# A change to a kernel

A Trainium2 kernel in Tile for eight cores. Each change is traced through the code before it is run; then its result is given, and at the end why.

## The reference

~~~python
import numpy as np
import jax
import jax.numpy as jnp
def _softmax(x, axis=-1):
    return jax.nn.softmax(x, axis=axis)
def _gelu(x):
    return jax.nn.gelu(x, approximate=True)
def _silu(x):
    return jax.nn.silu(x)
def _sigmoid(x):
    return jax.nn.sigmoid(x)
def _layernorm(x, axis=-1, eps=1e-05):
    m = jnp.mean(x, axis=axis, keepdims=True)
    v = jnp.var(x, axis=axis, keepdims=True)
    return (x - m) / jnp.sqrt(v + eps)
def _scatter_add(tgt, idx, src, axis=0):
    return tgt.at[idx].add(src)
def _segment_sum(src, seg, n):
    return jax.ops.segment_sum(src, seg, n)
kernel_name = 'mk_seq_postln_d1_jaxref_r4_962933'
def setup_float32(seed: int=0):
    np.random.seed(seed)
    _w = jnp.asarray
    def _L0_attn_setup():
        import jax, jax.numpy as jnp
        import numpy as np
        H = 16
        def _kernel(x, gamma, beta):
            mean = x.mean(axis=-1, keepdims=True)
            std = jnp.std(x, axis=-1, ddof=1, keepdims=True)
            xn = (x - mean) / (std + 1e-06)
            return jnp.square(gamma * xn + beta)
        key = jax.random.key(0)
        ks = jax.random.split(key, 9)
        B, T, C = (2, 512, 256)
        x = jax.random.normal(ks[0], (B, T, C), jnp.float32)
        Wqkv = jax.random.normal(ks[1], (C, 3 * C), jnp.float32) * 0.02
        bqkv = jnp.zeros((3 * C,), jnp.float32)
        gamma_q = jax.random.uniform(ks[2], (C,), jnp.float32)
        beta_q = jax.random.uniform(ks[3], (C,), jnp.float32)
        gamma_k = jax.random.uniform(ks[4], (C,), jnp.float32)
        beta_k = jax.random.uniform(ks[5], (C,), jnp.float32)
        Wo = jax.random.normal(ks[6], (C, C), jnp.float32) * 0.02
        bo = jnp.zeros((C,), jnp.float32)
        return {'x': x, 'Wqkv': Wqkv, 'bqkv': bqkv, 'gamma_q': gamma_q, 'beta_q': beta_q, 'gamma_k': gamma_k, 'beta_k': beta_k, 'Wo': Wo, 'bo': bo}
    _L0_attn_in = _L0_attn_setup()
    def _L0_ffn_setup():
        import jax, jax.numpy as jnp
        import numpy as np
        H = 256
        I = 512
        E = 8
        TOP_K = 2
        NUM_SHARED = 1
        key = jax.random.key(0)
        ks = jax.random.split(key, 9)
        s = 0.02
        x = jax.random.normal(ks[0], (2, 512, H), dtype=jnp.float32)
        sg_w = jax.random.normal(ks[1], (I, H), dtype=jnp.float32) * s
        su_w = jax.random.normal(ks[2], (I, H), dtype=jnp.float32) * s
        sd_w = jax.random.normal(ks[3], (H, I), dtype=jnp.float32) * s
        router_w = jax.random.normal(ks[4], (E, H), dtype=jnp.float32) * s
        routing_bias = jnp.zeros((E,), dtype=jnp.float32)
        wg = jax.random.normal(ks[5], (E, I, H), dtype=jnp.float32) * s
        wu = jax.random.normal(ks[6], (E, I, H), dtype=jnp.float32) * s
        wd = jax.random.normal(ks[7], (E, H, I), dtype=jnp.float32) * s
        return {'x': x, 'sg_w': sg_w, 'su_w': su_w, 'sd_w': sd_w, 'router_w': router_w, 'routing_bias': routing_bias, 'wg': wg, 'wu': wu, 'wd': wd}
    _L0_ffn_in = _L0_ffn_setup()
    _d = {'L0_attn_x': _L0_attn_in['x'], 'L0_attn_Wqkv': _L0_attn_in['Wqkv'], 'L0_attn_bqkv': _L0_attn_in['bqkv'], 'L0_attn_gamma_q': _L0_attn_in['gamma_q'], 'L0_attn_beta_q': _L0_attn_in['beta_q'], 'L0_attn_gamma_k': _L0_attn_in['gamma_k'], 'L0_attn_beta_k': _L0_attn_in['beta_k'], 'L0_attn_Wo': _L0_attn_in['Wo'], 'L0_attn_bo': _L0_attn_in['bo'], 'L0_ffn_sg_w': _L0_ffn_in['sg_w'], 'L0_ffn_su_w': _L0_ffn_in['su_w'], 'L0_ffn_sd_w': _L0_ffn_in['sd_w'], 'L0_ffn_router_w': _L0_ffn_in['router_w'], 'L0_ffn_routing_bias': _L0_ffn_in['routing_bias'], 'L0_ffn_wg': _L0_ffn_in['wg'], 'L0_ffn_wu': _L0_ffn_in['wu'], 'L0_ffn_wd': _L0_ffn_in['wd']}
    _x0 = _d['L0_attn_x']
    _d['L0_attn_x'] = jax.random.normal(jax.random.fold_in(jax.random.key(0), 1), (1, 4096, 256), dtype=_x0.dtype)
    del _x0
    return _d
def reference_float32(L0_attn_x, L0_attn_Wqkv, L0_attn_bqkv, L0_attn_gamma_q, L0_attn_beta_q, L0_attn_gamma_k, L0_attn_beta_k, L0_attn_Wo, L0_attn_bo, L0_ffn_sg_w, L0_ffn_su_w, L0_ffn_sd_w, L0_ffn_router_w, L0_ffn_routing_bias, L0_ffn_wg, L0_ffn_wu, L0_ffn_wd):
    def _L0_attn_ref(x, Wqkv, bqkv, gamma_q, beta_q, gamma_k, beta_k, Wo, bo):
        import jax, jax.numpy as jnp
        import numpy as np
        H = 16
        def _kernel(x, gamma, beta):
            mean = x.mean(axis=-1, keepdims=True)
            std = jnp.std(x, axis=-1, ddof=1, keepdims=True)
            xn = (x - mean) / (std + 1e-06)
            return jnp.square(gamma * xn + beta)
        B, T, C = x.shape
        D = C // H
        qkv = x @ Wqkv + bqkv
        q, k, v = jnp.split(qkv, 3, axis=2)
        kerq = _kernel(q, gamma_q, beta_q)
        kerk = _kernel(k, gamma_k, beta_k)
        kerq = kerq.reshape(B, T, H, D).transpose(0, 2, 1, 3)
        kerk = kerk.reshape(B, T, H, D).transpose(0, 2, 1, 3)
        vh = v.reshape(B, T, H, D).transpose(0, 2, 1, 3)
        kv = jnp.cumsum(jnp.einsum('bhtf,bhtg->bhtfg', kerk, vh), axis=2)
        out = jnp.einsum('bhtf,bhtfg->bhtg', kerq, kv)
        Z = 1.0 / (jnp.einsum('bhtf,bhtf->bht', kerq, jnp.cumsum(kerk, axis=2)) + 1e-06)
        out = out * Z[..., None]
        out = out.transpose(0, 2, 1, 3).reshape(B, T, C)
        return out @ Wo + bo
    def _L0_ffn_ref(x, sg_w, su_w, sd_w, router_w, routing_bias, wg, wu, wd):
        import jax, jax.numpy as jnp
        import numpy as np
        H = 256
        I = 512
        E = 8
        TOP_K = 2
        NUM_SHARED = 1
        orig_shape = x.shape
        xt = x.reshape(-1, H)
        T = xt.shape[0]
        shared = jax.nn.silu(xt @ sg_w.T) * (xt @ su_w.T) @ sd_w.T
        shared = shared / NUM_SHARED
        logits = xt @ router_w.T + routing_bias
        probs = jax.nn.sigmoid(logits)
        topk_p, topk_idx = jax.lax.top_k(probs, TOP_K)
        topk_p = topk_p / jnp.sum(topk_p, axis=-1, keepdims=True)
        w = jnp.zeros((T, E), dtype=xt.dtype)
        w = w.at[jnp.arange(T)[:, None], topk_idx].add(topk_p)
        g = jnp.einsum('th,eih->tei', xt, wg)
        u = jnp.einsum('th,eih->tei', xt, wu)
        h = jax.nn.silu(g) * u
        y = jnp.einsum('tei,ehi->teh', h, wd)
        routed = jnp.einsum('te,teh->th', w, y)
        return (shared + routed).reshape(orig_shape)
    x = L0_attn_x
    x = _layernorm(x + _L0_attn_ref(x, L0_attn_Wqkv, L0_attn_bqkv, L0_attn_gamma_q, L0_attn_beta_q, L0_attn_gamma_k, L0_attn_beta_k, L0_attn_Wo, L0_attn_bo), axis=-1)
    x = _layernorm(x + _L0_ffn_ref(x, L0_ffn_sg_w, L0_ffn_su_w, L0_ffn_sd_w, L0_ffn_router_w, L0_ffn_routing_bias, L0_ffn_wg, L0_ffn_wu, L0_ffn_wd), axis=-1)
    return x
_drawn_inputs = setup_float32
def setup_float32(seed=0):
    import zlib
    import numpy as np
    out = dict(_drawn_inputs(seed))
    spreads = {'L0_attn_bqkv': (0.0, 0.1), 'L0_attn_bo': (0.0, 0.1), 'L0_ffn_routing_bias': (0.0, 0.8)}
    factors = {'L0_attn_Wqkv': 8.0,
     'L0_attn_gamma_q': 8.0,
     'L0_attn_beta_q': 8.0,
     'L0_attn_gamma_k': 8.0,
     'L0_attn_beta_k': 8.0,
     'L0_ffn_router_w': 3.941,
     'L0_ffn_wg': 3.388,
     'L0_ffn_wu': 3.346,
     'L0_ffn_wd': 3.349,
     'L0_ffn_sg_w': 2.846,
     'L0_ffn_su_w': 2.678,
     'L0_ffn_sd_w': 2.689}
    for name, (base, spread) in spreads.items():
        noise = np.random.default_rng([zlib.crc32(name.encode()), seed]).standard_normal(out[name].shape)
        drawn = base * np.exp(spread * noise) if base else spread * noise
        out[name] = jnp.asarray(drawn.astype(out[name].dtype))
    for name, factor in factors.items():
        out[name] = (out[name] * factor).astype(out[name].dtype)
    return out
def setup_inputs():
    return {k: jnp.asarray(v).astype(jnp.bfloat16) for k, v in setup_float32(0).items()}
def reference(**inputs):
    out = reference_float32(**{k: v.astype(jnp.float32) for k, v in inputs.items()})
    return jax.tree.map(lambda v: v.astype(jnp.bfloat16), out)
~~~

## The kernel

This version passes the check below. Parts that the changes do not touch are left out, as marked.

~~~python
import ml_dtypes
import numpy as np
import concourse.bass as bass
import concourse.tile as tile
from concourse import libnrt, mybir
from concourse.dve_ops import TENSOR_MUL_SAT
BF = mybir.dt.bfloat16
F32 = mybir.dt.float32
ACTF = mybir.ActivationFunctionType
OP = mybir.AluOpType
RANKS = ("core_a", "core_b", "hbm")
P = 128
NT = 4
# ... lines 14 to 28 left out
def _const_table():
# ... lines 30 to 32 left out
    cols["ident"] = (p == m)
    cols["causal"] = (p <= m)
    cols["strict"] = (p < m)
    cols["ones"] = np.ones((P, P))
# ... lines 37 to 40 left out
    for k, v in cols.items():
        offs[k] = (at, v.shape[1])
        at += v.shape[1]
        parts.append(np.asarray(v, np.float32))
# ... lines 45 to 50 left out
def kernel(tc: tile.TileContext, ins: dict, outs: list) -> None:
# ... lines 52 to 86 left out
    V, S, T, GP = nc.vector, nc.scalar, nc.tensor, nc.gpsimd
    def values(eng, ap, lo_, hi_):
        _, v = nc.values_load_multi_w_load_instructions(
            ap,
            engines=[eng.engine],
            min_val=lo_,
            max_val=hi_,
            skip_runtime_bounds_check_because="a sum of 512 one-hot rows, floored where it is an extent",
        )
        return v
    ones = {}
    for eng, k in ((T, "pe"), (S, "act"), (V, "dve")):
        o1, o2 = eng.alloc_register(name=k + "_one"), eng.alloc_register(name=k + "_two")
        eng.reg_mov(o1, 1)
        eng.reg_mov(o2, 2)
        ones[k] = (o1, o2)
    import contextlib
    with contextlib.ExitStack() as st:
        cst = st.enter_context(tc.sbuf_pool(name="cst", bufs=1))
        xep = st.enter_context(tc.sbuf_pool(name="xep", bufs=8))
        wk = st.enter_context(tc.sbuf_pool(name="wk", bufs=2))
        psum = st.enter_context(tc.psum_pool(name="psum", bufs=1))
        def bank(i, shape, dt, name):
            return psum.tile(shape, dt, name=name, tag="bank%d" % i, offset=2048 * i)
        def ct(shape, dt, name):
            return cst.tile(shape, dt, name=name)
# ... lines 113 to 116 left out
        bo = ct([P, 256], BF, "bo")
        warm = ct([P, 512], BF, "warm")
        V.memset(warm[:], 0.0)
        V.memset(bq[:], 0.0)
        V.memset(bo[:], 0.0)
        eps = ct([P, 1], F32, "eps")
        V.memset(eps[:], 1e-5)
        vaug = ct([P, NT, H, G], BF, "vaug")
# ... lines 125 to 137 stand in the diff
        nc.scalar.dma_start(out=C[:, 0:P], in_=ctab[:, 0:P])
        nc.sync.dma_start(out=wqkv[:], in_=wv)
        nc.scalar.dma_start(out=bq[0:1, :], in_=ins["L0_attn_bqkv"][:].unsqueeze(0))
        nc.scalar.dma_start(out=C[:, P:], in_=ctab[:, P:])
        wgn = ct([P, 4, 256], BF, "wgn")
        wun = ct([P, 4, 256], BF, "wun")
        wdn = ct([P, 2, 512], BF, "wdn")
        sgu = ct([P, 256], BF, "sgu")
# ... lines 146 to 150 left out
        for j, m in ((1, "k"), (0, "q")):
            for i, n in enumerate(["gamma", "beta"]):
# ... lines 153 to 164 left out
        nc.sync.dma_start(out=bo[0:1, :], in_=ins["L0_attn_bo"][:].unsqueeze(0))
# ... lines 166 to 170 left out
        nc.sync.dma_start(out=rm[:], in_=rtab[bass.ds(pid * P, P), :])
        i8s = ct([P, 36], F32, "i8s")
        nc.sync.dma_start(out=i8s[:], in_=i8[:, :])
        iota8, blk8, tok, late = i8s[:, 0:8], i8s[:, 16:24], i8s[:, 24:28], i8s[:, 28:36]
        ios = ct([P, 288], FH, "ios")
        nc.sync.dma_start(out=ios[:], in_=io[:, :])
        io128, ifold, io32 = ios[:, 0:128], ios[:, 128:256], ios[:, 256:288]
        idf = ct([P, P], F32, "idf")
        def cc_(k):
            a, n = offs[k]
            return C[:, a : a + n]
        ident = cc_("ident")
        s16 = ct([16, 2 * 8 * G], BF, "s16")
        sall = ct([P, 2 * 8 * G], BF, "sall")
        wmine = ct([P, WEX], BF, "wmine")
# ... lines 186 to 192 stand in the diff
                replica_groups=[list(range(8))],
                shared_outs=[sall[:], wsh[:], wall[:], yall[:]],
                sems=9,
            )
        )
        sem_s, sem_h = cc.sems[0:2]
        sem_w, sem_y = cc.sems[2:5], cc.sems[5:9]
        st.enter_context(
# ... lines 201 to 209 left out
        def heat(i, n):
            wp = bank(i, [P, 512], F32, name="warmp")
            for _ in range(n):
                T.matmul(wp[:], warm[:, 0:P], warm[:], start=True, stop=True, skip_group_check=True)
        heat(0, 6)
        xT = ct([P, 2, 512], BF, "xT")
        for pair in range(2):
            tp = bank(6 + pair, [P, 2, 2 * P], BF, name="tp")
            for j in range(2):
                for hf in range(2):
                    T.transpose(
                        tp[:, hf, j * P : (j + 1) * P], xs[:, 2 * pair + j, hf * P : (hf + 1) * P], ident
                    )
            V.tensor_copy(xT[:, :, pair * 256 : (pair + 1) * 256], tp[:])
        V.tensor_copy(idf[:], ident)
# ... lines 225 to 229 left out
        kn = ct([P, NT, 256], BF, "kn")
# ... lines 231 to 235 left out
        def root(i):
            S.activation(rs[:, i], mv[:, i, :, 1], ACTF.Sqrt, scale=256.0 / 255.0)
        def rstd(i):
            V.tensor_scalar(rs[:, i], rs[:, i], 1e-6, None, OP.add)
            V.reciprocal(rs[:, i], rs[:, i])
        def bstat(i, tb):
            V.bn_stats(bs[:, i, tb, :], src[i, tb])
        def baggr(i, tb):
            V.bn_aggr(mv[:, i, tb, :], bs[:, i, tb, :])
        def normed(i, tb):
            if i == 1 and tb < 3:
                S.activation(
                    xn[:, i, tb, :], src[i, tb], ACTF.Identity, bias=nm[:, tb : tb + 1], scale=rs[:, i, tb : tb + 1]
                )
            else:
                V.tensor_scalar(
                    xn[:, i, tb, :], src[i, tb], mv[:, i, tb, 0:1], rs[:, i, tb : tb + 1], OP.subtract, OP.mult
                )
        def flip(i, b):
            tp = bank(b, [P, 2, 512], BF, name="tpn")
            for tb in range(NT):
                for hf in range(2):
                    T.transpose(tp[:, hf, tb * P : (tb + 1) * P], xn[:, i, tb, hf * P : (hf + 1) * P], ident)
            return tp
        def square(i, hf, tp):
            S.activation(
                (qF, kT)[i][:, hf, :],
                tp[:, hf, :],
                ACTF.Square,
                bias=gcf[:, i, 1, hf : hf + 1],
                scale=gcf[:, i, 0, hf : hf + 1],
            )
        def parity(hf):
            for pr in range(2):
                V.tensor_scalar(qT[:, pr, hf, :], qF[:, hf, :], pq[:, pr : pr + 1], None, OP.mult)
        pieces = []
        for w_, base in ((wgn, 0), (wun, 1024)):
            for hf in range(2):
                pieces.append((base + hf * 512, [(w_[:, b, hf * P : (hf + 1) * P]) for b in range(4)]))
        for bb in range(2):
            pieces.append((2048 + bb * 512, [wdn[:, j, (2 * bb + i) * P : (2 * bb + i + 1) * P] for i in range(2) for j in range(2)]))
        wtps = {}
        inc_w = []
        def wflip(n, b):
            wtps[n] = bank(b, [P, 512], BF, name="wtp")
            for i, s in enumerate(pieces[n][1]):
                T.transpose(wtps[n][:, i * P : (i + 1) * P], s, ident)
        def wout(n, on_act=True):
            base = pieces[n][0]
            (S.copy if on_act else V.tensor_copy)(wmine[:, base : base + 512], wtps[n][:])
        def wsend(n):
            a, b = n * 1024, (n + 1) * 1024
            inc_w.append(
                cc.remote_dma_broadcast_einops(
                    wall[:, :, a:b], wmine[:, a:b], remote_sem=sem_w[n], repeat="R p f -> S p R f"
                )
            )
        def proj_kv(tb):
            ts = slice(tb * P, (tb + 1) * P)
            kv = bank(tb, [P, 512], F32, name="kv")
            kvs.append(kv)
# ... lines 297 to 299 left out
            T.matmul(kv[:], cc_("row0"), bq[:, 256:768], start=False, stop=True)
        def proj_q(tb):
            ts = slice(tb * P, (tb + 1) * P)
            qp = bank(4 + tb, [P, 256], F32, name="qp")
            src[0, tb] = qp[:]
            T.matmul(qp[:], cc_("row0"), bq[:, 0:256], start=True, stop=False)
            T.matmul(qp[:], xT[:, 0, ts], wqkv[:, 0, 0:256], start=False, stop=False)
            T.matmul(qp[:], xT[:, 1, ts], wqkv[:, 1, 0:256], start=False, stop=True)
        def values_out(tb):
            S.copy(vaug[:, tb, :, 0:D], kvs[tb][:, 256:512].rearrange("p (h g) -> p h g", h=H))
        for tb in range(NT):
            proj_kv(tb)
        for tb in range(NT):
            proj_q(tb)
        for tb in range(NT):
# ... lines 315 to 320 left out
        V.scalar_tensor_tensor(nm[:], mv[:, 1, :, 0], -1.0, rs[:, 1], OP.mult, OP.mult)
        for tb in range(1, NT):
            bstat(0, tb)
        for tb in range(NT):
# ... lines 325 to 331 left out
        for tb in range(NT):
            normed(0, tb)
        GP.tensor_copy(gcf[:], gc[:])
        heat(0, 3)
        tk = flip(1, 1)
        for hf in range(2):
# ... lines 338 to 341 left out
        for hf in range(2):
            kb = bank((2, 5)[hf], [P, NT, P], BF, name="kb")
            kbs.append(kb)
            for tb in range(NT):
                T.transpose(kb[:, tb, :], kT[:, hf, tb * P : (tb + 1) * P], ident)
        tq = flip(0, 4)
        for hf in range(2):
            V.tensor_copy(kn[:, :, hf * P : (hf + 1) * P], kbs[hf][:])
# ... lines 350 to 352 left out
        blk2 = cc_("block").unsqueeze(1).to_broadcast([P, 2, 8 * G])
        def local_state(dst, t2, first, last):
            for hf in range(2):
                T.matmul(
                    dst[:, hf, :],
                    kn[:, t2, hf * P : (hf + 1) * P],
                    vaug[:, t2, hf * 8 : hf * 8 + 8, :],
                    start=first and hf == 0,
                    stop=last,
                    skip_group_check=True,
                )
        kt = bank(6, [P, 2, 8 * G], F32, name="kt")
        for hf in range(2):
            for tb in range(NT):
                T.matmul(
                    kt[:, hf, :],
                    kn[:, tb, hf * P : (hf + 1) * P],
# ... lines 370 to 372 left out
                    skip_group_check=True,
# ... lines 374 to 388 left out
        inc_s = cc.remote_dma_broadcast_einops(sall[:], s16[:], remote_sem=sem_s, repeat="R f c -> S (R f) c")
        inc_h = cc.remote_dma_broadcast_einops(wsh[:], wshm[:], remote_sem=sem_h, repeat="R p f -> S p R f")
# ... lines 391 to 402 left out
        lbs = ct([P, NT, 6], F32, "lbs")
        lmv = ct([P, NT, 2], F32, "lmv")
        lrs = ct([P, NT], F32, "lrs")
        lnm = ct([P, NT], F32, "lnm")
        rwT = ct([P, 2, 8], BF, "rwT")
        ACT_TILES = ((0, 2), (0, 2, 3), (0, 1, 2), (0, 2))
        def scores(tb, pair):
            ts = slice(tb * P, (tb + 1) * P)
            js = (2 * pair, 2 * pair + 1)
            base = (0, 2, 0, 2, 4, 6, 0, 2)[2 * tb + pair]
# ... lines 413 to 418 left out
            for j, sc in zip(js, scs):
                dst = pTs[tb][:, 4 * j : 4 * j + 4, :]
# ... lines 421 to 423 left out
                else:
                    V.tensor_tensor(dst, sc[:], causal4, OP.mult)
        pres = {}
        def earlier(tb):
            pres[tb] = bank(4 + tb, [P, 2, 8 * G], F32, name="pre")
            for t2 in range(tb):
                local_state(pres[tb], t2, t2 == 0, False)
        def prefix(tb):
            T.matmul(pres[tb][:], rm[:], sall[:], start=tb == 0, stop=True, skip_group_check=True)
        def masked(tb):
            V.tensor_tensor(kvl[:, tb], pres[tb][:], blk2, OP.mult)
        tail = {}
        def st1(tb):
            ts = slice(tb * P, (tb + 1) * P)
            o = bank(4 + tb, [P, H, G], F32, name="o")
            tail[tb] = o
            for n in range(H):
                j, hf, pr = n // 4, (n % 4) // 2, n % 2
                h = hf * 8 + 2 * j + pr
                T.matmul(o[:, h, :], pTs[tb][:, n, :], vaug[:, tb, h, :], start=n == 0, stop=False, skip_group_check=True)
            for hf in range(2):
                T.matmul(
                    o[:, hf * 8 : hf * 8 + 8, :], qF[:, hf, ts], kvl[:, tb, hf, :],
                    start=False, stop=hf == 1, skip_group_check=True,
                )
        def stz(tbs):
            for tb in tbs:
                V.tensor_scalar(z[:, tb], tail[tb][:, :, D], 1e-6, None, OP.add)
            for tb in tbs:
                V.reciprocal(z[:, tb], z[:, tb])
            for tb in tbs:
                V.tensor_tensor(
                    at[:, tb], tail[tb][:, :, 0:D], z[:, tb].unsqueeze(2).to_broadcast([P, H, D]), OP.mult
                )
        def st2(tb):
            tp = bank(4 + tb, [P, 256], BF, name="atp")
            for hf in range(2):
                T.transpose(tp[:, hf * P : (hf + 1) * P], at[:, tb, hf * 8 : hf * 8 + 8, :], ident)
            S.copy(aT[:, tb], tp[:].rearrange("p (h t) -> p h t", h=2))
        def st3(tb):
            r = bank(4 + tb, [P, 256], F32, name="prj")
            tail[tb] = r
            T.matmul(r[:], cc_("row0"), bo[:], start=True, stop=False)
            T.matmul(r[:], ident, xs[:, tb, :], start=False, stop=False)
            T.matmul(r[:], aT[:, tb, 0, :], wo[:, 0, :], start=False, stop=False)
            T.matmul(r[:], aT[:, tb, 1, :], wo[:, 1, :], start=False, stop=True)
        def stb(tb):
            V.bn_stats(lbs[:, tb, :], tail[tb][:])
        def sta(tb):
            V.bn_aggr(lmv[:, tb, :], lbs[:, tb, :])
        def sqrt2(p):
            S.activation(lrs[:, 2 * p : 2 * p + 2], lmv[:, 2 * p : 2 * p + 2, 1], ACTF.Sqrt, bias=eps[:])
        def rcp2(p):
            t2 = slice(2 * p, 2 * p + 2)
            V.reciprocal(lrs[:, t2], lrs[:, t2])
            if p == 0:
                V.scalar_tensor_tensor(lnm[:, t2], lmv[:, t2, 0], -1.0, lrs[:, t2], OP.mult, OP.mult)
        def st4(tb):
            r = tail[tb]
            if tb < 2:
                S.activation(
                    x1[:, tb, :], r[:], ACTF.Identity, bias=lnm[:, tb : tb + 1], scale=lrs[:, tb : tb + 1]
                )
            else:
                V.tensor_scalar(
                    x1[:, tb, :], r[:], lmv[:, tb, 0:1], lrs[:, tb : tb + 1], OP.subtract, OP.mult
                )
        def st5(tb):
            ts = slice(tb * P, (tb + 1) * P)
            tp = bank(4 + tb, [P, 2, P], F32, name="xtp")
# ... lines 494 to 496 left out
            S.copy(hv, tp[:])
            tail[tb] = tp
        def stl(tb):
            ts = slice(tb * P, (tb + 1) * P)
            hv = hi[:, ts, :].rearrange("p t h -> p h t")
            V.tensor_tensor(lo[:, ts, :].rearrange("p t h -> p h t"), tail[tb][:], hv, OP.subtract)
        def st6(tb):
            ts = slice(tb * P, (tb + 1) * P)
            for n, (s_, hf) in enumerate([(hi, 0), (hi, 1), (lo, 0), (lo, 1)]):
                T.matmul(lg[:, tb, :], s_[:, ts, hf], rwT[:, hf, :], start=n == 0, stop=n == 3)
        for tb in range(NT):
# ... lines 508 to 510 left out
        for tb in range(NT):
# ... lines 512 to 560 left out
        rtp = bank(1, [P, 16], BF, name="rtp")
        for hf in range(2):
            T.transpose(rtp[:, hf * 8 : hf * 8 + 8], rwn[:, hf * P : (hf + 1) * P], ident[0:8, 0:8])
# ... lines 564 to 570 left out
        S.copy(rwT[:], rtp[:].rearrange("p (h e) -> p h e", h=2))
        lg = bank(0, [P, NT, 8], F32, name="lg")
# ... lines 573 to 579 left out
        S.activation(dummy[:], lrs[:, 0:1], ACTF.Sigmoid)
# ... lines 581 to 584 left out
        for hf in range(2):
            for which in range(2):
                a = hf * P + which * 64
                GP.tensor_copy(wsg[:, which, hf], wsh[:, :, a : a + 64])
        hTs = pTs[0].rearrange("p (b n) t -> p b (n t)", b=4)
        ssl = pTs[1].rearrange("p (b n) t -> p b (n t)", b=4)
        for i in range(2):
            yS.append(pTs[3].rearrange("p h t -> p (h t)")[:, i * 1024 : (i + 1) * 1024].rearrange("p (t h) -> p t h", h=2))
        sup = pTs[2].rearrange("p (b n) t -> p b (n t)", b=4)
        U32 = mybir.dt.uint32
        def shared_up(b):
            pair = []
            for which in range(2):
                ps = bank(((2, 3), (4, 5), (6, 7), (4, 5))[b][which], [P, 512], F32, name="sgu_ps")
                pair.append(ps)
                for hf in range(2):
                    T.matmul(ps[:], wsg[:, which, hf, 2 * b : 2 * b + 2, :], hi[:, :, hf], start=hf == 0, stop=hf == 1)
            S.activation(ssl[:, b, :], pair[0][:], ACTF.Silu)
            S.copy(sup[:, b, :], pair[1][:])
# ... lines 604 to 610 stand in the diff
                xe[:].rearrange("p t h -> p (t h)").bitcast(U32), hi32, idx[:, e * 32 : e * 32 + 33], True
            )
            return xe
        pb = ct([P, NT, 8], F32, "pb")
        V.tensor_tensor(pb[:], lg[:], rbb[:].unsqueeze(1).to_broadcast([P, NT, 8]), OP.add)
        S.activation(pb[:], pb[:], ACTF.Sigmoid)
        S.activation(dummy[:], pb[:, 0, 0:1], ACTF.Silu)
        mx = ct([P, NT, 8], F32, "mx")
        mi = ct([P, NT, 8], U32, "mi")
        for tb in range(NT):
            V.max(mx[:, tb, :], pb[:, tb, :])
        for tb in range(NT):
            V.max_index(mi[:, tb, :], mx[:, tb, :], pb[:, tb, :])
        mif = ct([P, 2, NT], F32, "mif")
        V.tensor_copy(mif[:], mi[:, :, 0:2].rearrange("p b c -> p c b"))
        oh = ct([P, 2, NT, 8], BF, "oh")
        i8b = iota8.unsqueeze(1).unsqueeze(1).to_broadcast([P, 2, NT, 8])
        mib = mif[:].unsqueeze(3).to_broadcast([P, 2, NT, 8])
        V.tensor_tensor(oh[:], i8b, mib, OP.is_equal)
        ohs = ct([P, NT, 8], BF, "ohs")
        V.tensor_tensor(ohs[:], oh[:, 0], oh[:, 1], OP.add)
        ogt = ct([P, 2, NT, 8], BF, "ogt")
        V.tensor_tensor(ogt[:], i8b, mib, OP.is_gt)
        m16 = ct([P, 8], F32, "m16")
        V.tensor_scalar(m16[:], mif[:].rearrange("p c b -> p (c b)"), 16.0, None, OP.mult)
        shared_up(0)
        shared_up(1)
        rk = bank(1, [P, NT + 1, 8], F32, name="rk")
        T.matmul(rk[:, 0:NT, :], cc_("strict"), ohs[:], start=True, stop=False, skip_group_check=True)
        for tb in range(NT):
            T.matmul(
                rk[:, tb + 1 :, :],
                cc_("ones"),
                ohs[:, tb, :].unsqueeze(1).to_broadcast([P, NT - tb, 8]),
                start=False,
# ... lines 646 to 654 stand in the diff
        R2 = ct([P, NT, 8], F32, "R2")
        V.tensor_copy(R2[:], rk[:, 0:NT, :])
        pos = ct([P, 8], F32, "pos")
        V.tensor_reduce(pos[:], pt[:], axis=mybir.AxisListType.X, op=OP.add)
        cnt = ct([1, 8], mybir.dt.uint16, "cnt")
        V.tensor_scalar(cnt[:], rk[0:1, NT, :], 1.0, None, OP.max)
        sm = ct([P, NT], F32, "sm")
        V.tensor_tensor(sm[:], mx[:, :, 0], mx[:, :, 1], OP.add)
        fi = ct([P, 8], mybir.dt.int32, "fi")
        V.tensor_scalar(fi[:], pos[:], 1.0 / 16.0, -0.46875, OP.mult, OP.add)
        kr = ct([P, 8], F32, "kr")
        V.tensor_tensor(kr[:], pos[:], m16[:], OP.add)
# ... lines 667 to 682 stand in the diff
            wp = bank(2 + c, [P, 512], F32, name="wp")
            for tb in range(NT):
                T.matmul(
                    wp[:, tb * P : (tb + 1) * P], w2[:, c, tb : tb + 1].to_broadcast([P, P]), ident, start=True, stop=True
                )
            wrow = wk.tile([P, 512], BF, name="wrow")
            S.copy(wrow[:], wp[:])
            wrows.append(wrow)
        shared_up(3)
        B = ct([P, 8, 32], FH, "B")
        V.tensor_tensor(
            B[:], io32.unsqueeze(1).to_broadcast([P, 8, 32]), fl[:].unsqueeze(2).to_broadcast([P, 8, 32]), OP.is_equal
        )
        A = ct([P, 8, P], FH, "A")
        for i in (6, 7):
            GP.tensor_scalar(A[:, i, :], io128, key[:, i : i + 1], None, OP.is_equal)
        for i in range(6):
            V.tensor_scalar(A[:, i, :], io128, key[:, i : i + 1], None, OP.is_equal)
            if i == 2:
                V.tensor_tensor(
                    B[:].rearrange("p (c b) r -> p c b r", c=2),
                    B[:].rearrange("p (c b) r -> p c b r", c=2),
                    tok.unsqueeze(1).unsqueeze(3).to_broadcast([P, 2, NT, 32]),
                    OP.mult,
                )
        ip = bank(0, [P, 32], F32, name="ip")
        for i in range(8):
            T.matmul(ip[:], A[:, i, :], B[:, i, :], start=i == 0, stop=i == 7)
        iw = ct([P, 8, 32], FH, "iw")
        idx = ct([P, 257], mybir.dt.uint16, "idx")
        GP.memset(idx[:, 256:257], 0)
        iq = bank(1, [P, 256], F32, name="iq")
        V.tensor_tensor(
            iw[:], ip[:].unsqueeze(1).to_broadcast([P, 8, 32]), blk8.unsqueeze(2).to_broadcast([P, 8, 32]), OP.mult
        )
        T.matmul(iq[:], ifold, iw[:], start=True, stop=True)
        for h2 in range(2):
# ... lines 720 to 730 stand in the diff
            V.tensor_reduce(pc[:], pt3[:], axis=mybir.AxisListType.X, op=OP.add)
            V.tensor_tensor(
                dd[:],
                blk8.unsqueeze(1).unsqueeze(1).to_broadcast([P, NT, 2, 8]),
                pc[:].rearrange("p (c b) -> p b c", c=2).unsqueeze(3).to_broadcast([P, NT, 2, 8]),
                OP.mult,
            )
# ... lines 738 to 745 stand in the diff
            cc.wait_inc(sem_w[i], inc_w[i], acquire=[wall[:, :, i * 1024 : (i + 1) * 1024]])
        regs = {}
        def extents(eng, k):
            ns = values(eng, cnt[0:1, 0:8], 1, 512)
            o1, o2 = ones[k]
            for e in range(0, 8, 2):
                r = [eng.shape_register(2 * e + i) for i in range(4)]
                full = lambda a, n: [(a, n), (o1, o1), (o1, o1), (o1, o1)]
                eng.move_shape(r, [full(o1, ns[e]), full(o2, ns[e]), full(o1, ns[e + 1]), full(o2, ns[e + 1])])
# ... lines 755 to 761 stand in the diff
            )
        turn = [0]
        def up(e, xe):
            p1, p2 = regs["pe", e]
            a1, a2 = regs["act", e]
            v1, v2 = regs["dve", e]
            hT = wk.tile([P, 4, 512], BF, name="hT", bufs=3)
            for b in range(4):
                gu = []
                k = turn[0] % 3
                turn[0] += 1
                for which in range(2):
                    ps = bank(2 * k + which, [P, 512], F32, name="gu")
                    gu.append(ps)
                    for hf in range(2):
                        a = which * 1024 + hf * 512 + b * P
                        T.matmul(
                            ps[:].shape_from_register(p1),
                            wall[:, e, a : a + P],
                            xe[:, 0:512, hf].shape_from_register(p2),
# ... lines 782 to 784 left out
                sl = wk.tile([P, 512], BF, name="sl", bufs=4)
                S.activation(sl[:].shape_from_register(a1), gu[0][:].shape_from_register(a1), ACTF.Silu)
                V.custom_op(
                    TENSOR_MUL_SAT,
                    out=hT[:, b, :].shape_from_register(v1),
                    in0=gu[1][:].shape_from_register(v1),
                    in1=sl[:].shape_from_register(v1),
# ... lines 792 to 795 left out
        def down(e, hT):
            p1, p2 = regs["pe", e]
            for hf in range(2):
                y = bank({0: 4, 7: 0}.get(e, 6) + hf, [P, 512], F32, name="y")
                for b in range(4):
                    a = 2048 + b * 256 + hf * P
                    T.matmul(
                        y[:].shape_from_register(p1),
                        wall[:, e, a : a + P],
                        hT[:, b, :].shape_from_register(p1),
# ... lines 806 to 824 stand in the diff
            if 0 < n < 4:
# ... lines 826 to 837 stand in the diff
                    racc[tb][:], hTs[:, b, ts], wsh[:, :, 256 + b * 32 : 288 + b * 32],
                    start=b == 0, stop=False, skip_group_check=True,
                )
            for s_ in (hi, lo):
                for hf in range(2):
                    T.matmul(
# ... lines 844 to 890 stand in the diff
            to = libnrt.PhysicalAddress.from_phys(dst, node_id=arm.node_id_4)
            mask, left = 0, libnrt.get_dma_mask_from_physical(int(arm) % 128, dst)
            for _ in range(8):
                mask |= left & -left
                left &= left - 1
# ... lines 896 to 902 stand in the diff
                    dma_engine_mask=mask,
                )
            if me == 0:
# ... lines 906 to 911 stand in the diff
~~~

## The check

Each version is built for the chip and then run in the instruction-level simulator with its race detector on. The run must end, and the outputs must be finite and agree with the reference within bounds. A version can fail by a data race, a semaphore race, a deadlock, NaN or inf, wrong values, a read of memory that it has not written, or a refusal by the build. The simulator fills memory that was never written with NaN and refuses most reads of bytes that still belong to an earlier tile. Tile gives a tile its slot at its first write; tiles of one tag take their slots in the order in which the code first writes them, while other ready work may be reordered; a deadlock over slots is found when the kernel is built.

## Change 1, to the kernel above

~~~diff
--- before.py
+++ after.py
@@ -125,13 +125,14 @@
         V.memset(vaug[:, :, :, D:G], 1.0)
         dummy = ct([P, 1], F32, "dummy")
         S.activation(dummy[:], eps[:], ACTF.Sqrt)
-        yT = ct([P, 1544, 2], BF, "yT")
-        GP.memset(yT[:], 0.0)
+        yTs = [ct([P, 772 + 256 * i, 2], BF, "yT%d" % i) for i in range(2)]
+        for t in yTs:
+            GP.memset(t[:], 0.0)
         yS = [ct([P, 512, 2], BF, "yS%d" % i) for i in range(2)]
         for t in yS:
             GP.memset(t[:], 0.0)
         pdum = ct([P, 8], BF, "pdum")
-        GP.affine_select(pdum[:], yT[:, 0:4, :], [[1, 8]], OP.is_ge, 0.0, base=0, channel_multiplier=-1)
+        GP.affine_select(pdum[:], yTs[0][:, 0:4, :], [[1, 8]], OP.is_ge, 0.0, base=0, channel_multiplier=-1)
         xv = x[0].rearrange("(b p) c -> p b c", p=P)
         wv = ins["L0_attn_Wqkv"][:, :].rearrange("(h p) n -> p h n", p=P)
         nc.sync.dma_start(out=xs[:], in_=xv)
@@ -186,7 +187,6 @@
         wall = ct([P, 8, WEX], BF, "wall")
         wshm = ct([P, WSH], BF, "wshm")
         wsh = ct([P, 8, WSH], BF, "wsh")
-        ymine = ct([P, NT, 256], BF, "ymine")
         yall = ct([P, 8, NT, 256], BF, "yall")
         cc = st.enter_context(
             tc.collective(
@@ -604,7 +604,7 @@
         def shared_mul(b):
             V.tensor_tensor(hTs[:, b, :], sup[:, b, :], ssl[:, b, :], OP.mult)
         hi32 = hi[:].rearrange("p t h -> p (t h)").bitcast(U32)
-        yT32 = yT[:, 0:1026, :].rearrange("p t h -> p (t h)").bitcast(U32)
+        yT32 = [t[:, 0 : 514 + 256 * i, :].rearrange("p t h -> p (t h)").bitcast(U32) for i, t in enumerate(yTs)]
         def dispatch(e):
             xe = xep.tile([P, 516, 2], BF, name="xe")
             GP.indirect_copy(
@@ -646,9 +646,14 @@
                 stop=tb == NT - 1,
                 skip_group_check=True,
             )
-        op_ = bank(0, [P, 8], F32, name="op_")
+        op_ = bank(0, [P, 3, 8], F32, name="op_")
         for i in range(8):
-            T.matmul(op_[:], cc_("ones"), ogt[:, i // NT, i % NT, :], start=i == 0, stop=i == 7)
+            T.matmul(
+                op_[:, i % NT // 2, :], cc_("ones"), ogt[:, i // NT, i % NT, :],
+                start=i == 0, stop=False, skip_group_check=True,
+            )
+        for tb in range(2):
+            T.matmul(op_[:, 2, :], cc_("ones"), ohs[:, tb, :], start=False, stop=tb == 1, skip_group_check=True)
         shared_up(2)
         pt = ct([P, 2, NT, 8], F32, "pt")
         V.tensor_tensor(pt[:], oh[:], rk[:, 0:NT, :].unsqueeze(1).to_broadcast([P, 2, NT, 8]), OP.mult)
@@ -667,16 +672,23 @@
         V.reciprocal(sm[:], sm[:])
         fl = ct([P, 8], F32, "fl")
         V.tensor_copy(fl[:], fi[:])
-        off = ct([P, 8], F32, "off")
-        V.tensor_tensor(off[:], op_[:], late, OP.add)
+        off = ct([P, 2, 8], F32, "off")
+        V.tensor_tensor(off[:], op_[:, 0:2, :], late.unsqueeze(1).to_broadcast([P, 2, 8]), OP.add)
         w2 = ct([P, 2, NT], BF, "w2")
         V.tensor_tensor(
             w2[:], mx[:, :, 0:2].rearrange("p b c -> p c b"), sm[:].unsqueeze(1).to_broadcast([P, 2, NT]), OP.mult
         )
         key = ct([P, 8], F32, "key")
         V.scalar_tensor_tensor(key[:], fl[:], -16.0, kr[:], OP.mult, OP.add)
-        offi = ct([1, 8], mybir.dt.uint16, "offi")
-        V.tensor_copy(offi[:], off[0:1, :])
+        offi = ct([1, 3, 8], mybir.dt.uint16, "offi")
+        T0 = ct([P, 8], F32, "T0")
+        V.tensor_copy(T0[:], op_[:, 2, :])
+        V.tensor_scalar(off[:, 1, :], off[:, 1, :], T0[:, 0:1], None, OP.add)
+        V.tensor_copy(offi[:, 0:2, :], off[0:1, :])
+        V.tensor_copy(offi[:, 2, :], T0[0:1, :])
+        ends = ct([1, 1], mybir.dt.uint16, "ends")
+        V.tensor_scalar(ends[:], T0[0:1, 0:1], 1.0, None, OP.max)
+        V.tensor_tensor(off[:, 1, :], off[:, 1, :], T0[:], OP.subtract)
         wB = ct([P, NT, 2, P, 2], BF, "wB")
         wrows = []
         for c in range(2):
@@ -720,11 +732,17 @@
             V.tensor_copy(idx[:, h2 * 128 : (h2 + 1) * 128], iq[:, h2 * 128 : (h2 + 1) * 128])
         order = [1, 2, 3, 4, 5, 6, 7, 0]
         xes = {e: dispatch(e) for e in order}
-        cidx = ct([P, 65], mybir.dt.uint16, "cidx")
+        cidx = ct([P, 2, 33], mybir.dt.uint16, "cidx")
+        GP.memset(cidx[:, :, 32:33], 0)
         dd = ct([P, NT, 2, 8], FH, "dd")
         def combine_rows():
             R3 = ct([P, NT, 8], F32, "R3")
-            V.tensor_tensor(R3[:], R2[:], off[:].unsqueeze(1).to_broadcast([P, NT, 8]), OP.add)
+            V.tensor_tensor(
+                R3[:].rearrange("p (w b) e -> p w b e", w=2),
+                R2[:].rearrange("p (w b) e -> p w b e", w=2),
+                off[:].unsqueeze(2).to_broadcast([P, 2, 2, 8]),
+                OP.add,
+            )
             pt3 = ct([P, 2, NT, 8], F32, "pt3")
             V.tensor_tensor(pt3[:], oh[:], R3[:].unsqueeze(1).to_broadcast([P, 2, NT, 8]), OP.mult)
             pc = ct([P, 8], F32, "pc")
@@ -738,8 +756,7 @@
         def combine_index():
             cp = bank(1, [P, 64], F32, name="cp")
             T.matmul(cp[:], ifold, dd[:], start=True, stop=True)
-            V.memset(cidx[:, 64:65], 0)
-            V.tensor_copy(cidx[:, 0:64], cp[:])
+            V.tensor_copy(cidx[:, :, 0:32], cp[:].rearrange("p (q n) -> p q n", q=2))
         combine_rows()
         shared_mul(0)
         for i in range(3):
@@ -755,7 +772,14 @@
                 regs[k, e], regs[k, e + 1] = r[0:2], r[2:4]
         for eng, k in ((S, "act"), (V, "dve"), (T, "pe")):
             extents(eng, k)
-        offr = values(GP, offi[0:1, :], 0, 1025)
+        def end_extents(eng, k):
+            o1, o2 = ones[k]
+            r = [eng.shape_register(16 + i) for i in range(2)]
+            n = values(eng, ends[:], 1, 256)[0]
+            eng.move_shape(r, [[(a, n), (o1, o1), (o1, o1), (o1, o1)] for a in (o1, o2)])
+            regs[k, "end"] = r
+        offr = [values(GP, offi[0:1, w, :], 0, 513 + 256 * w) for w in range(2)]
+        offn = values(GP, offi[0:1, 2, :], 0, 256)
         for c in range(2):
             GP.tensor_copy(
                 wB[:, :, c], wrows[c][:].rearrange("p (b t) -> p b t", b=NT).unsqueeze(3).to_broadcast([P, NT, P, 2])
@@ -806,19 +830,33 @@
                         start=b == 0,
                         stop=b == 3,
                     )
-                dst = yS[e % 4][:, :, hf] if e else yT[:, 0:512, hf]
                 a1, a2 = regs["act", e]
                 v1, v2 = regs["dve", e]
-                if hf == 0:
-                    S.activation(dst.shape_from_register(a2), y[:].shape_from_register(a1), ACTF.Copy)
-                else:
-                    V.tensor_copy(dst.shape_from_register(v2), y[:].shape_from_register(v1))
+                if e:
+                    dst = yS[e % 4][:, :, hf]
+                    if hf == 0:
+                        S.activation(dst.shape_from_register(a2), y[:].shape_from_register(a1), ACTF.Copy)
+                    else:
+                        V.tensor_copy(dst.shape_from_register(v2), y[:].shape_from_register(v1))
+                    continue
+                for w in range(2):
+                    k = ("act", "dve")[hf]
+                    r1, r2 = regs[k, e] if w else regs[k, "end"]
+                    m = 512 if w else 256
+                    dst = yTs[w][:, 0:m, hf].shape_from_register(r2)
+                    src_ = y[:, 0:m].shape_from_register(r1)
+                    if hf == 0:
+                        S.activation(dst, src_, ACTF.Copy)
+                    else:
+                        V.tensor_copy(dst, src_)
             if e == 0:
                 return
-            GP.tensor_copy(
-                yT[:].rearrange("p t h -> p (t h)").bitcast(U32)[:, bass.ds(offr[e], 512)],
-                yS[e % 4].rearrange("p t h -> p (t h)").bitcast(U32),
-            )
+            ys32 = yS[e % 4].rearrange("p t h -> p (t h)").bitcast(U32)
+            for w in range(2):
+                GP.tensor_copy(
+                    yTs[w][:].rearrange("p t h -> p (t h)").bitcast(U32)[:, bass.ds(offr[w][e], 256)],
+                    ys32[:, bass.ds(offn[e], 256)] if w else ys32[:, 0:256],
+                )
         hts = {}
         for n, e in enumerate(order):
             hts[e] = up(e, xes[e])
@@ -826,12 +864,15 @@
                 shared_mul(n)
             if n == 4:
                 combine_index()
+            if n == 5:
+                end_extents(S, "act")
+                end_extents(V, "dve")
             if n >= 2:
                 down(order[n - 2], hts[order[n - 2]])
         for e in order[6:]:
             down(e, hts[e])
         racc = [bank(b, [P, 256], F32, name="racc") for b in (2, 3, 6, 7)]
-        for tb in range(NT):
+        def base(tb):
             ts = slice(tb * P, (tb + 1) * P)
             for b in range(4):
                 T.matmul(
@@ -844,47 +885,65 @@
                         racc[tb][:, hf * P : (hf + 1) * P], s_[:, ts, hf], ident,
                         start=False, stop=False, skip_group_check=True,
                     )
-        S.activation(dummy[:], yT[:, 0, 0:1], ACTF.Sqrt, scale=0.0)
+        S.activation(dummy[:], yTs[0][:, 0, 0:1], ACTF.Sqrt, scale=0.0)
         ygs = []
         for q in range(2):
             yg = xep.tile([P, 516, 2], BF, name="xe")
             ygs.append(yg)
             GP.indirect_copy(
-                yg[:].rearrange("p t h -> p (t h)").bitcast(U32), yT32, cidx[:, q * 32 : q * 32 + 33], True
-            )
-        def weigh(q, j):
-            yv = ygs[q][:, j * 256 : (j + 1) * 256]
-            tb = 2 * q + j
+                yg[:].rearrange("p t h -> p (t h)").bitcast(U32), yT32[q], cidx[:, q, :], True
+            )
+        def weigh(tb):
+            yv = ygs[tb // 2][:, tb % 2 * 256 : (tb % 2 + 1) * 256]
             V.tensor_tensor(yv, yv, wB[:, tb].rearrange("p c t h -> p (c t) h"), OP.mult)
+        def gathered(tb):
             for c in range(2):
                 for hf in range(2):
+                    a = tb % 2 * 256 + c * P
                     T.matmul(
-                        racc[tb][:, hf * P : (hf + 1) * P],
-                        ygs[q][:, j * 256 + c * P : j * 256 + (c + 1) * P, hf],
-                        ident,
+                        racc[tb][:, hf * P : (hf + 1) * P], ygs[tb // 2][:, a : a + P, hf], ident,
                         start=False, stop=c == 1 and hf == 1, skip_group_check=True,
                     )
-        for q in range(2):
-            t2 = slice(2 * q, 2 * q + 2)
-            weigh(q, 0)
-            weigh(q, 1)
-            for j in range(2):
-                V.bn_stats(lbs[:, 2 * q + j, :], racc[2 * q + j][:])
-            for j in range(2):
-                V.bn_aggr(lmv[:, 2 * q + j, :], lbs[:, 2 * q + j, :])
-            S.activation(lrs[:, t2], lmv[:, t2, 1], ACTF.Sqrt, bias=eps[:])
-            V.reciprocal(lrs[:, t2], lrs[:, t2])
-            V.scalar_tensor_tensor(lnm[:, t2], lmv[:, t2, 0], -1.0, lrs[:, t2], OP.mult, OP.mult)
-            for j in range(2):
-                tb = 2 * q + j
-                if j == 1:
-                    S.activation(
-                        ymine[:, tb, :], racc[tb][:], ACTF.Identity, bias=lnm[:, tb : tb + 1], scale=lrs[:, tb : tb + 1]
-                    )
-                else:
-                    V.tensor_scalar(
-                        ymine[:, tb, :], racc[tb][:], lmv[:, tb, 0:1], lrs[:, tb : tb + 1], OP.subtract, OP.mult
-                    )
+        def moments(tb):
+            V.bn_stats(lbs[:, tb, :], racc[tb][:])
+            V.bn_aggr(lmv[:, tb, :], lbs[:, tb, :])
+        def rroot(t):
+            S.activation(lrs[:, t], lmv[:, t, 1], ACTF.Sqrt, bias=eps[:])
+        def rinv(t):
+            V.reciprocal(lrs[:, t], lrs[:, t])
+            V.scalar_tensor_tensor(lnm[:, t], lmv[:, t, 0], -1.0, lrs[:, t], OP.mult, OP.mult)
+        def normal_act(tb):
+            S.activation(
+                kn[:, tb, :], racc[tb][:], ACTF.Identity, bias=lnm[:, tb : tb + 1], scale=lrs[:, tb : tb + 1]
+            )
+        def normal_dve(tb):
+            V.tensor_scalar(
+                kn[:, tb, :], racc[tb][:], lmv[:, tb, 0:1], lrs[:, tb : tb + 1], OP.subtract, OP.mult
+            )
+        for tb in range(NT):
+            base(tb)
+            if tb >= 2:
+                gathered(tb - 2)
+        gathered(2)
+        gathered(3)
+        weigh(0)
+        weigh(1)
+        moments(0)
+        rroot(slice(0, 1))
+        moments(1)
+        rinv(slice(0, 1))
+        rroot(slice(1, 2))
+        normal_act(0)
+        weigh(2)
+        rinv(slice(1, 2))
+        normal_act(1)
+        weigh(3)
+        moments(2)
+        moments(3)
+        rroot(slice(2, 4))
+        rinv(slice(2, 4))
+        normal_dve(2)
+        normal_act(3)
         for arm in tc.SwitchCoreId([mybir.EngineType.Pool, mybir.EngineType.SP], n=128):
             me = arm.logical % 8
             dst = libnrt.logical_to_physical_core_id(arm.logical - me, arm.node_id_4) % 128
@@ -896,7 +955,7 @@
             for tb in range(NT if me else 0):
                 cc.remote_dma(
                     yall[:, me, tb, :],
-                    ymine[:, tb, :],
+                    kn[:, tb, :],
                     remote_sem=sem_y[tb],
                     pid=to.pnc,
                     routing_id=to.rid,
@@ -906,6 +965,6 @@
                 ov = out[0].rearrange("(r b p) c -> p r b c", r=8, p=P)
                 for tb in range(NT):
                     if tb % 2 == 0:
-                        nc.sync.dma_start(out=ov[:, 0, tb : tb + 2, :], in_=ymine[:, tb : tb + 2, :])
+                        nc.sync.dma_start(out=ov[:, 0, tb : tb + 2, :], in_=kn[:, tb : tb + 2, :])
                     cc.wait_inc(sem_y[tb], 56, acquire=[yall[:, 1:8, tb, :]])
                     nc.sync.dma_start(out=ov[:, 1:8, tb, :], in_=yall[:, 1:8, tb, :])
~~~

### Trace

1. The hunks, in the diff's order.
 - `yT` [P,1544,2] becomes `yTs`, with 772 and 1028 rows. Both are zeroed by GP, and `pdum` reads `yTs[0]`.
 - `ymine` is dropped.
 - `yT32` becomes a pair of views of 514 and 770 rows.
 - `op_` in bank 0 grows to [P,3,8], with planes for two windows and one count plane.
 - `off` becomes [P,2,8] and `offi` [1,3,8]; `T0` and `ends` are new.
 - `cidx` becomes [P,2,33], with GP zeroing column 32. `R3` adds a per-window offset, and `combine_index` writes `cidx[:, :, 0:32]`.
 - `end_extents` uses shape registers 16 and 17; GP loads `offr` (two lists) and `offn`.
 - `down` splits its writes and its GP copies by window; `end_extents` is called at n == 5.
 - The tail is rewritten as `base`, `weigh`, `gathered`, `moments`, `rroot`, `rinv`, `normal_act` and `normal_dve`, writing `kn`. The remote DMAs and the output DMA then read `kn`.

2. Space. `yT` took 1544*4 = 6176 bytes per partition; `yTs` takes 3088 + 4112 = 7200. Dropping `ymine` frees 4*256*2 = 2048 bytes. The few small tiles added (`T0`, `ends` and the growth of `off`, `offi` and `cidx`) do not make this a meaningful growth.

3. `op_`. The plane index `i % NT // 2` gives 0,0,1,1,0,0,1,1 for i = 0 to 7. Only i = 0 has `start`. Does plane 1 or plane 2 add to stale data? The Trainium skill's PSUM page says that the starting matmul clears the bits of the whole bank, and that a later matmul overwrites where the bit is clear. So i = 2 overwrites plane 1, i = 3, 6 and 7 add, and the first `ohs` matmul overwrites plane 2. The same page has matmuls start and complete in issue order. The output is F32 and uses 96 bytes of the bank.

4. Offsets. Plane w of `op_` counts the choices in the window whose expert is below e. Plane 2 is T0[e], the choices of e in blocks 0 and 1.
 - The values of `late` are left out; the old bound of 1025 for 1024 choices fits 0 for expert 0 and 1 for the others.
 - Window 0: offset at most 512+1 = 513, and 513+256 = 769 fits 772.
 - Window 1: `T0[:, 0:1]` is added, giving at most 513+256 = 769, and 769+256 = 1025 fits 1028.
 - The source slice is `ys32[:, bass.ds(offn[e], 256)]` with `offn` at most 256, ending at 512, inside `yS`.
 - The subtraction of `T0` follows the copies into `offi` in the code, so `offi` keeps the larger value and `R3` gets the smaller. Rank plus off[1] for expert e is op1 + late + T0[0] + (rank − T0[e]), which is the row where the GP copy puts it. For e = 0 it is the plain rank, matching the write of the first `cnt[0]` rows.

5. Overwrites. Do later copies destroy valid rows? Order is 1 to 7, then 0. Expert 2 starts at expert 1's start plus its count, so only the surplus rows are replaced. Expert 0 writes max(T0[0],1) rows in window 0 and `cnt[0]` rows in window 1, while expert 1 starts one row past those counts if `late` is as above. `ends` never exceeds `cnt[0]`, because both are floored at 1 and T0[0] is at most the total, so `y[:, 0:256]` is read only where `down` wrote. That question closes.

6. Registers. `extents` reaches shape register 2*6+3 = 15, so 16 and 17 do not clash. `end_extents` is called for ACT and DVE at n == 5, while `down(0, ...)` comes in the loop over `order[6:]`, so both `"end"` keys exist. GP now loads 24 values instead of 8. The Trainium skill does not say how many registers an engine or a shape bank has, so no fault can be shown there.

7. `cidx`. Row q starts at q*66 bytes, a multiple of 2 for uint16, which meets the element rule on the Trainium skill's SBUF page. Columns 0 to 31 come from `cp`, and column 32 from the GP memset, so all 33 index columns are written. Index 0 names row 0 of a zeroed window. `dd` holds rows up to 769, exact in fp16. `R3` uses [P,2,2,8] views on both inputs and its output, which agree.

8. `kn` for `ymine`. `kn` is [P,NT,256] BF, the shape of `ymine`. Its earlier readers (`kt` and `local_state`) come far before in code, so the writes in `normal_act` and `normal_dve` are ordered behind them. `tb` 0, 1 and 3 go through `normal_act`, and 2 through `normal_dve`; all four blocks are written before the DMAs.

9. The tail, in call order. The loop `for tb in range(NT): base(tb)` with `if tb >= 2: gathered(tb - 2)` gives base 0, base 1, base 2, gathered 0, base 3, gathered 1. Then come `gathered(2)` and `gathered(3)`, and only then `weigh(0)`, `weigh(1)`, with `weigh(2)` and `weigh(3)` later.
 - `gathered(tb)` reads `ygs[tb // 2][:, a : a + P, hf]` as a matmul operand.
 - `weigh(tb)` does `V.tensor_tensor(yv, yv, wB..., OP.mult)` in place on the same rows of `ygs[tb // 2]`.
 Which value does the matmul see?

10. Block 0 by hand. `yg` 0 is written by `indirect_copy`. `gathered(0)` is the next access to rows 0 to 255 of that tile. Dependencies come from the access history in the order of the code, so this read follows the indirect copy. `weigh(0)` is a later write to the same bytes, and so must wait for that read. The matmul therefore adds the raw rows. The reordering allowed to ready work cannot move `weigh(0)` ahead, because its write conflicts with a read recorded earlier. Blocks 1, 2 and 3 behave alike: `gathered(3)` precedes `weigh(3)`.

11. Could the weighting enter elsewhere? `wB` is filled from `wrows` and, in the printed lines, read only by `weigh`. The old code had the multiplication and the matmuls inside `weigh`, multiplication first. In the new code nothing reads `ygs` after `weigh`, so its product is lost.

12. Size of the effect. The reference weights the two chosen experts by `topk_p` divided by its sum, so the weights add to 1 and lie near one half when the two probabilities are alike. Here both carry weight 1. The routed part is then about twice its proper size, while the residual and shared parts in `base` are unchanged. With `wg`, `wu` and `wd` scaled by about 3.35, an expert output is of the order of 0.5 to 0.7 against unit-variance `x1`. The final layer norm rescales the whole sum only, so the wrong mix stays. All numbers stay finite, and `racc` is read by `moments` only after all its matmuls.

13. Remaining order. `moments(0)` to `rinv(slice(0, 1))` and the later calls write `lmv`, `lrs` and `lnm` before the normalisation of each block. `ygs` takes `xe` slots of experts already used. Neither stops the run.

14. Weighing. The window arithmetic holds, and the register counts remain unproved either way. The certain fault, on every schedule, is `gathered` traced before `weigh`: the combine uses unweighted expert rows. The run is forecast to end with finite output that differs from the reference beyond the bounds.

Verdict before the run: it gives wrong values (chance of passing: 3 in 100).

### Result

The version gave wrong values.

~~~text
AssertionError: relative error 3.378700e-01 > 2e-2
assert 0.3378700078346941 < 0.02
~~~

## Trying a fix

Steps 9 to 11 found this fault: every `gathered` is traced before its `weigh`, so unweighted rows enter `racc`. The message's 3.378700e-01 is the check's relative error, and 2e-2 is its bound. Each block needs `weigh` first; reordering the calls supplies that and keeps both helpers.

~~~diff
--- before.py
+++ after.py
@@ -921,12 +921,10 @@
                 kn[:, tb, :], racc[tb][:], lmv[:, tb, 0:1], lrs[:, tb : tb + 1], OP.subtract, OP.mult
             )
+        weigh(0)
+        weigh(1)
         for tb in range(NT):
             base(tb)
             if tb >= 2:
                 gathered(tb - 2)
-        gathered(2)
-        gathered(3)
-        weigh(0)
-        weigh(1)
         moments(0)
         rroot(slice(0, 1))
@@ -936,7 +934,9 @@
         normal_act(0)
         weigh(2)
+        gathered(2)
         rinv(slice(1, 2))
         normal_act(1)
         weigh(3)
+        gathered(3)
         moments(2)
         moments(3)
~~~

Each block's product is now written before its matmuls read it, and each `moments` call still follows that block's `gathered`. No tile, bank or register is added, and the four `racc` tiles lie in separate banks. The window offsets recount to matching rows for copies and indices. The remaining risk is a second numeric fault in the window code, which the large error could have hidden; it looks small. Chance of passing: 91 in 100.

The patched version was refused by the build.

~~~text
(IndirectCopy: I-1469)Source Kernel "test_kernel:timed_kernel"File "kernel.py",line 893 [INTERNAL_ERROR] [NCC_IXCG864] ISA check failed - Please open a support ticket at https:/issues/new. You may also be able to obtain more information using the 'XLA_IR_DEBUG' and 'XLA_HLO_DEBUG' environment variables.
~~~

### A second try, on top of the first

The first fault is very likely gone; the same `indirect_copy` lines were in the version that reached the comparison. The message names an IndirectCopy, I-1469, at line 893, which fails an ISA check; it prints no rule. The remaining one with changed operands reads `cidx[:, q, :]`. Rows of 33 uint16 put q = 1 at byte 66, which is not a multiple of 4; before the change it was 32*2 = 64, and `idx` starts at e*64. The likely fault is therefore `cidx = ct([P, 2, 33], ...)`. A repair has to align row 1 and keep index 32 of window 0 a separate zero, since overlapping rows would let a window 1 row number exceed the 514 rows. Rows of 64 start at bytes 0 and 128. The `offi` rows, 16 bytes apart, need nothing.

~~~diff
--- before.py
+++ after.py
@@ -733,5 +733,5 @@
         order = [1, 2, 3, 4, 5, 6, 7, 0]
         xes = {e: dispatch(e) for e in order}
-        cidx = ct([P, 2, 33], mybir.dt.uint16, "cidx")
+        cidx = ct([P, 2, 64], mybir.dt.uint16, "cidx")
         GP.memset(cidx[:, :, 32:33], 0)
         dd = ct([P, NT, 2, 8], FH, "dd")
@@ -892,5 +892,5 @@
             ygs.append(yg)
             GP.indirect_copy(
-                yg[:].rearrange("p t h -> p (t h)").bitcast(U32), yT32[q], cidx[:, q, :], True
+                yg[:].rearrange("p t h -> p (t h)").bitcast(U32), yT32[q], cidx[:, q, 0:33], True
             )
         def weigh(tb):
~~~

Both index rows now start where accepted `idx` slices start, at multiples of 64 bytes, and only their 33 written columns are read. The tile grows from 132 to 256 bytes per partition, well inside the space `ymine` freed, less the 1024 more of `yTs`. The values stay as they were. The risk is that the unprinted rule concerns the source length of 514 or 770, though 512 and 1026 were accepted. Chance of passing: 88 in 100.

The patched version passed the check.

The passing run confirms that weighting before the matmuls gives values within bounds, and that the 64-wide rows satisfy the build; the patched version was not run on a chip. The patches cure both faults, keep the windows and widen `cidx` by only 124 bytes per partition. The multiple of 4 remains an inference. The run of the first patch was refused by the build and printed no values, so the new order of the calls was first confirmed by the last run.

## Why change 1 failed

The first fault is decided by Tile's tracking, which follows the order in which the code makes its accesses. A read traced before an in-place write takes the old bytes, and the write waits for it. Before the change, `weigh` held the multiplication and its matmuls together, multiplication first, so no call order could part them.

The second fault is decided by the build's ISA check on the indirect copy. An indirect copy whose index operand meets the 2-byte element rule may still be refused. What the runs bear out is narrower than a stated rule: between the two patches, with the same 33 indices and the same source views, a row stride of 66 bytes was refused and one of 128 was accepted, while the same `indirect_copy` lines with 66-byte rows were in the version that reached the comparison. The old slices `cidx[:, q * 32 : q * 32 + 33]` began at bytes 0 and 64, and the build accepted them. The message names no operand, so the start of row 1 at byte 66 is an inference from these runs.

A chip would compute the same wrong sum from the first order, because the program itself encodes it (not run).

The trace in hindsight. Step 10 decided the wrong values: `gathered(0)` reads the rows before `weigh(0)` rewrites them, and step 11 showed that nothing reads the product.

Step 7 found row 1 of `cidx` at byte 66 and passed it by the 2-byte element rule alone, which did not settle whether the instruction accepts that start.

Step 12 has a false number, which does not touch the verdict: it puts an expert output at 0.5 to 0.7. The printed scales give gate and up projections a spread of about 1.08 and 1.07, their gated product an rms near 0.7, and the down projection multiplies that by about 1.52, so an unweighted expert output is near 1.1.

Steps 4 and 5 took the values of `late`, whose definition is left out, from the old bound of 1025. Step 6 left the register counts open.

The patched version passed with the window offsets, `end_extents`, the three planes of `op_` and the reuse of `kn` all as the change wrote them. The check accepts them together, registers included.

To carry over. When a helper that scales a buffer in place and then consumes it is split into two, check at each call site that the scaling call is traced before the consuming one; a tracker that follows code order will faithfully preserve the wrong order. When a change repacks an index tile, also compare the byte start of each slice with the starts that the same instruction was already accepted with.
